# A change to a kernel

A Trainium2 kernel in raw Bass for eight cores. Each change is traced through the code before it is run; then its result is given, and at the end why.

## The inputs

The reference program's inputs, by name, type and shape, before any split over the cores:

~~~text
L0_attn_a_x: float32 [8, 2048, 1024]
L0_attn_a_Wq: float32 [1024, 1024]
L0_attn_a_Wk: float32 [1024, 1024]
L0_attn_a_Wv: float32 [1024, 1024]
L0_attn_b_norm1_w: float32 [1024]
L0_attn_b_Wq: float32 [1024, 1024]
L0_attn_b_Wk: float32 [1024, 1024]
L0_attn_b_Wv: float32 [1024, 1024]
L0_attn_b_beta_w: float32 [1024, 1]
L0_attn_b_beta_b: float32 [1]
L0_attn_b_Wo: float32 [1024, 1024]
L0_attn_b_alpha_logit: float32 [1024]
L0_attn_b_norm2_w: float32 [1024]
L0_attn_b_w_gate: float32 [1024, 2048]
L0_attn_b_w_up: float32 [1024, 2048]
L0_attn_b_w_down: float32 [2048, 1024]
L0_ffn_w_router: float32 [1024]
L0_ffn_W1: float32 [1024, 4096]
L0_ffn_b1: float32 [4096]
L0_ffn_W2: float32 [4096, 1024]
L0_ffn_b2: float32 [1024]
~~~

## The kernel

This version passes the check below. Parts that the changes do not touch are left out, as marked.

~~~python
import numpy as np
import ml_dtypes
from contextlib import ExitStack
import concourse.bass as bass
import concourse.mybir as mybir
from concourse.bass_utils import run_bass_kernel_spmd
F32 = mybir.dt.float32
BF16 = mybir.dt.bfloat16
I32 = mybir.dt.int32
AF = mybir.ActivationFunctionType
ALU = mybir.AluOpType
AX = mybir.AxisListType.X
BF = ml_dtypes.bfloat16
P = 128
B = 8
T = 2048
D = 1024
# ... lines 18 to 22 left out
ND = D // P
# ... lines 24 to 30 left out
def build_consts():
    c = {}
    c['ident16'] = np.eye(P, dtype=np.float32).astype(BF)
    c['ident32'] = np.eye(P, dtype=np.float32)
    c['ones32'] = np.ones((P, P), dtype=np.float32)
    jj = np.arange(P)[:, None]
    ii = np.arange(P)[None, :]
    c['mask_jle'] = (jj <= ii).astype(np.float32).astype(BF)
    c['mask_gt'] = (jj > ii).astype(np.float32).astype(BF)
    c['mask_jlt'] = (jj < ii).astype(np.float32).astype(BF)
    c['ones16'] = np.ones((P, 1), dtype=np.float32).astype(BF)
    tok = np.arange(P)[:, None] + P * np.arange(NT)[None, :]
    c['nlater'] = (T - 1 - tok).astype(np.float32)
    c['tokbig'] = (2 * T + tok).astype(np.float32)
    c['lane16'] = np.tile(np.arange(P, dtype=np.float32), (P, 1)).astype(BF)
    perm = np.zeros((P, 32), dtype=np.float32)
    perm[:, 0:8] = np.arange(8)
    perm[:, 8:15] = P * np.arange(1, 8)
# ... lines 49 to 55 stand in the diff
    c['mean_scale'] = np.tile(np.array(mean_scale, dtype=np.float32), (P, 1))
    return c
SIGNALS = [
    [('a_wv0', 16), ('ab_xrl0', 64), ('ab_m_dmm', 64)],
    [('ab_m_lst', 3)],
# ... lines 61 to 95 left out
    [('a_xadd1', 64), ('ab_wo_ld', 16), ('ab_wg1', 16)],
    [('a_xadd2', 48), ('ab_wq_ld', 16), ('ab_wu1', 16)],
    [('a_xadd3', 48)],
    [('a_xlast', 32)],
    [('a_xsum', 2)],
# ... lines 101 to 110 stand in the diff
    [('ab_uev1', 16)],
    [('ab_omm', 16)],
    [('ab_oev', 16)],
    [('ab_xl', 16)],
    [('ab_xin0', 32)],
# ... lines 116 to 172 left out
    [('ab_xst1', 16)],
    [('ab_xst2', 16)],
    [('ab_xst3', 16)],
    [('zrow', 16)],
    [('v0_ldw1', 64), ('v1_ldw1', 64)],
# ... lines 178 to 184 stand in the diff
class Mem:
    def __init__(self, nc, es):
        self.nc = nc
        self.es = es
    def sb(self, name, shape, dtype):
        return self.es.enter_context(self.nc.sbuf_tensor(name, list(shape), dtype))
    def ps(self, name, shape, dtype=F32):
        return self.es.enter_context(self.nc.psum_tensor(name, list(shape), dtype))
def build_nc():
# ... lines 194 to 196 left out
    wD = {}
    for nm, shape in [('aWq', [D, D]), ('aWk', [D, D]), ('aWv', [D, D]), ('f_router', [1, D]), ('fW1', [D, FF]), ('fb1', [P, FF // P]), ('fW2', [FF, D]), ('fb2', [1, D]), ('b_n1', [P, D // P]), ('bWq', [D, D]), ('bWk', [D, D]), ('bWv', [D, D]), ('b_betaw', [P, D // P]), ('b_betab', [1, 1]), ('bWo', [D, D]), ('b_alpha', [P, D // P]), ('b_n2', [P, D // P]), ('b_gate', [D, HID]), ('b_up', [D, HID]), ('b_down', [HID, D])]:
        wD[nm] = nc.dram_tensor(nm, shape, F32, kind='ExternalInput').ap()
    cD = {}
    for nm, arr in consts.items():
        dt = BF16 if arr.dtype == BF else F32
        cD[nm] = nc.dram_tensor('c_' + nm, list(arr.shape), dt, kind='ExternalInput').ap()
# ... lines 204 to 209 left out
    with es:
        b = Mem(nc, es)
        emit(b, consts, cD, wD, x_all, out, sel_dram, upd_dram, y_dram)
    return nc
def emit(b, consts, cD, wD, x_all, out, sel_dram, upd_dram, y_dram):
# ... lines 215 to 223 left out
    def sem(name):
        return handles[name]
    def at(name, count):
        return bases[name] + count
# ... lines 228 to 233 left out
    cS = {}
    for nm, arr in consts.items():
        dt = BF16 if arr.dtype == BF else F32
        cS[nm] = b.sb('cs_' + nm, arr.shape, dt)
# ... lines 238 to 263 left out
    def at_kib(name, shape, dtype, kib):
        return nc.alloc_sbuf_tensor_at(name, list(shape), dtype, offset=arena + int(kib * 1024))
# ... lines 266 to 273 left out
    r_bcs = [at_kib('r_bc', (P, D), F32, 120), at_kib('r_bc1', (P, D), F32, 130.25)]
# ... lines 275 to 294 left out
    def center_router(v, r_bc):
        v.tensor_reduce(out=m_red[:, 0:1], in_=r_bc[:, :], axis=AX, op=ALU.add)
        v.drain()
        v.tensor_scalar(out=m_red[:, 0:1], in0=m_red[:, 0:1], scalar1=-1.0 / D, scalar2=None, op0=ALU.mult)
        v.drain()
        v.tensor_scalar(out=r_bc[:, :], in0=r_bc[:, :], scalar1=m_red[:, 0:1], scalar2=None, op0=ALU.add)
        v.drain()
    def router_dot_tile(v, inv, tt, i):
        v.scalar_tensor_tensor(out=dot_scrs[inv][i % 2], in0=x_tok[:, tt * D:(tt + 1) * D], scalar=1.0, in1=r_bcs[inv][:, :],
                               op0=ALU.mult, op1=ALU.mult, accum_out=m_dot[:, tt:tt + 1])
        if i % 2 == 1:
            v.drain()
    def emit_attn_a():
# ... lines 308 to 349 left out
        def attn_a_sync(s):
            s.dma_start(out=upd_dram.ap()[0:1, :], in_=cD['zrow']).then_inc(sem('zrow'), 16)
            for h in range(4):
                s.dma_start(out=wv32[:, 2 * h * D:2 * (h + 1) * D].rearrange('p (k n) -> p k n', k=2),
                            in_=wD['aWv'].rearrange('(k p) n -> p k n', p=P)[:, 2 * h:2 * h + 2, :]).then_inc(sem(f'a_wv{h}'), 16)
# ... lines 355 to 373 left out
        def attn_a_gpsimd(g):
# ... lines 375 to 377 left out
            for nm in consts:
                g.dma_start(out=cS[nm][:, :], in_=cD[nm]).then_inc(sem('ld_c'), 16)
            g.wait_ge(sem('a_wvmm'), at('a_wvmm', 1))
            g.dma_start(out=wq16[:, :].rearrange('p (k n) -> p k n', k=ND),
                        in_=wD['aWq'].rearrange('(k p) n -> p k n', p=P)).then_inc(sem('a_wq'), 16)
            for gi in range(NGRP):
                g.wait_ge(sem('a_coef'), at('a_coef', gi + 1))
                for j in range(4):
# ... lines 386 to 390 left out
                    g.tensor_scalar(out=diag_of(n), in0=cS['ident32'][:, :], scalar1=coef[:, n:n + 1], scalar2=1.0,
                                    op0=ALU.mult, op1=ALU.mult).then_inc(sem('a_diag'), 1)
                if gi == NGRP - 2:
                    g.wait_ge(sem('a_ymm'), at('a_ymm', ymm_no(4 * (NT - 2) + 3)))
                    g.wait_ge(sem('a_z'), at('a_z', NT - 1))
                    g.dma_start(out=wk16[:, :].rearrange('p (k n) -> p k n', k=ND),
                                in_=wD['aWk'].rearrange('(k p) n -> p k n', p=P)).then_inc(sem('a_wk'), 16)
            g.wait_ge(sem('a_ytr'), at('a_ytr', NT))
            g.dma_start(out=r_bcs[0][:, :], in_=wD['f_router'][0, :].partition_broadcast(P)).then_inc(sem('v0_ldr'), 16)
            g.dma_start(out=b2_bcs[0][:, :], in_=wD['fb2'][0, :].partition_broadcast(P)).then_inc(sem('v0_ldb2'), 16)
            g.dma_start(out=fb1_s[:, :], in_=wD['fb1']).then_inc(sem('ld_fb1'), 16)
            for i in range(NT - 2):
# ... lines 403 to 407 left out
                g.dma_start(out=x_tok[:, tt * D:(tt + 1) * D], in_=x_all[0, tt * P:(tt + 1) * P, :],
                            accum_op=ALU.add).then_inc(sem(f'a_xadd{i % 4}'), 16)
# ... lines 410 to 412 left out
            g.dma_start(out=mod_buf[0]['w1'][:, :].rearrange('p (k n) -> p k n', k=ND),
                        in_=wD['fW1'].rearrange('(k p) n -> p k n', p=P)[:, :, 0:D]).then_inc(sem('v0_ldw1'), 16)
        @blk.scalar
        def attn_a_scalar(s):
# ... lines 417 to 441 left out
            def z_scale(tt):
# ... lines 443 to 446 left out
                s.activation(out=z_of(tt), in_=x_tile(n), func=AF.Identity, scale=coef[:, n:n + 1]).then_inc(sem('a_z'), 1)
# ... lines 448 to 489 left out
        def attn_a_tensor(t):
            t.wait_ge(sem('ld_c'), at('ld_c', total('ld_c')))
# ... lines 492 to 568 left out
        def attn_a_vector(v):
# ... lines 570 to 591 left out
            def coefs(gi):
# ... lines 593 to 601 left out
                v.tensor_tensor(out=coef[:, c0:c0 + 4], in0=dotw[:, c0:c0 + 4], in1=inv8[:, c0:c0 + 4],
                                op=ALU.mult).then_inc(sem('a_coef'), 1)
# ... lines 604 to 630 left out
            v.wait_ge(sem('ld_c'), at('ld_c', total('ld_c')))
# ... lines 632 to 664 left out
            for c in range(ND):
                sc = s_fm[:, (c % 2) * T:(c % 2 + 1) * T]
                v.wait_ge(sem('a_mmm'), at('a_mmm', c + 1))
                v.tensor_tensor_scan(out=sc[:, 1:T], data0=decay[:, 1:T], data1=mps[c % 2][:, 1:T], initial=0.0,
                                     op0=ALU.mult, op1=ALU.add).then_inc(sem('a_scan'), 1)
# ... lines 670 to 672 left out
                for side in range(2):
                    tt = c + side * (NT // 2)
                    v.tensor_tensor(out=x_tok[:, tt * D:(tt + 1) * D], in0=x_tok[:, tt * D:(tt + 1) * D],
                                    in1=sc[:, side::2], op=ALU.mult).then_inc(sem('a_prod'), 1)
# ... lines 677 to 681 left out
            for side in range(2):
                tt = ND - 1 + side * (NT // 2)
                v.tensor_tensor(out=x_tok[:, tt * D:(tt + 1) * D], in0=x_tok[:, tt * D:(tt + 1) * D],
                                in1=x_last[:, side * D:(side + 1) * D], op=ALU.add).then_inc(sem('a_xsum'), 1)
# ... lines 686 to 737 left out
    def norm_scales(v, g):
# ... lines 739 to 744 left out
        v.scalar_tensor_tensor(out=bsc[:, 4 * g:4 * g + 4], in0=mean4, scalar=-1.0, in1=ab_sq8[:, 8 * g + 4:8 * g + 8],
                               op0=ALU.mult, op1=ALU.mult).then_inc(sem('ab_asc'), 1)
    def emit_mod(inv):
        V = f'v{inv}_'
# ... lines 749 to 777 left out
        def mod_gpsimd(g):
# ... lines 779 to 785 left out
            if inv == 0:
                g.dma_start(out=w2[:, :].rearrange('p (k n) -> p k n', k=ND),
                            in_=wD['fW2'].rearrange('(k p) n -> p k n', p=P)[:, 0:ND, :]).then_inc(sem(V + 'ldw2'), 16)
            for q in range(1, NQ4):
                g.wait_ge(sem(V + 'h1mm'), at(V + 'h1mm', up0[q]))
                g.dma_start(out=w1[:, :].rearrange('p (k n) -> p k n', k=ND),
                            in_=wD['fW1'].rearrange('(k p) n -> p k n', p=P)[:, :, q * D:(q + 1) * D]).then_inc(sem(V + 'ldw1'), 16)
                g.wait_ge(sem(V + 'h2mm'), at(V + 'h2mm', 16 * q))
                g.dma_start(out=w2[:, :].rearrange('p (k n) -> p k n', k=ND),
                            in_=wD['fW2'].rearrange('(k p) n -> p k n', p=P)[:, q * ND:(q + 1) * ND, :]).then_inc(sem(V + 'ldw2'), 16)
                if inv == 0 and q == 1:
                    g.dma_start(out=bwk[:, :].rearrange('p (k n) -> p k n', k=ND), in_=wD['bWk'].rearrange('(k p) n -> p k n', p=P)).then_inc(sem('ab_wk_ld'), 16)
                    g.dma_start(out=n1w, in_=wD['b_n1']).then_inc(sem('ab_vecs'), 16)
                    g.dma_start(out=n2w, in_=wD['b_n2']).then_inc(sem('ab_vecs'), 16)
                    g.dma_start(out=alph, in_=wD['b_alpha']).then_inc(sem('ab_vecs'), 16)
                    g.dma_start(out=btw, in_=wD['b_betaw']).then_inc(sem('ab_vecs'), 16)
                    g.dma_start(out=swv_tmp[0:1, 0:1], in_=wD['b_betab']).then_inc(sem('ab_vecs'), 16)
                if inv == 0 and q == 2:
                    g.wait_ge(sem(V + 'h2ev'), at(V + 'h2ev', 16))
                    g.dma_start(out=bwv[:, :].rearrange('p (k n) -> p k n', k=ND), in_=wD['bWv'].rearrange('(k p) n -> p k n', p=P)).then_inc(sem('ab_wv_ld'), 16)
            if inv == 0:
                g.wait_ge(sem('zrow'), at('zrow', 16))
                g.wait_ge(sem(V + 'gidx'), at(V + 'gidx', 1))
                for tt in range(NT):
# ... lines 810 to 814 left out
                    g.indirect_dma_start(out=x_tok[:, tt * D:(tt + 1) * D], out_offset=None, in_=upd_dram.ap()[0:1 + P * min(tt + 1, 8), :],
                                         in_offset=bass.IndirectOffsetOnAxis(idx_add[:, tt:tt + 1], axis=0), bounds_check=bcz_reg,
                                         oob_is_err=True, compute_op=ALU.add).then_inc(sem(f'ab_xin{tt // 2}'), 16)
            else:
                g.wait_ge(sem(V + 'xst'), at(V + 'xst', 64))
                for rt in range(8):
                    g.wait_ge(sem(V + 'h2ev'), at(V + 'h2ev', 48 + 2 * rt + 2))
                    g.indirect_dma_start(out=out, out_offset=bass.IndirectOffsetOnAxis(idx_sel[:, rt:rt + 1], axis=0),
                                         in_=acc[:, rt * D:(rt + 1) * D], in_offset=None, bounds_check=bc2_reg, oob_is_err=True,
                                         compute_op=ALU.add).then_inc(sem(V + 'sadd'), 16)
# ... lines 825 to 847 left out
        def mod_vector(v):
# ... lines 849 to 858 left out
            v.tensor_tensor(out=m_score[:, :], in0=m_dot[:, :], in1=st['rstd'][:, :], op=ALU.mult).then_inc(sem(V + 'score'), 1)
            v.scalar_tensor_tensor(out=st['nmr'][:, :], in0=ag2[:, 0::2], scalar=mean_f, in1=st['rstd'][:, :], op0=ALU.mult, op1=ALU.mult)
            v.tensor_scalar(out=st['rstd1'][:, :], in0=st['rstd'][:, :], scalar1=1.0, scalar2=None, op0=ALU.add).then_inc(sem(V + 'nmr'), 1)
            v.drain()
            v.memset(rk[:, 0:256], 0.0)
            def score_diag(g):
                v.tensor_tensor(out=sdg[:, g * 512:(g + 1) * 512].rearrange('p (q t) -> p q t', q=4),
                                in0=cS['ident32'][:, :].unsqueeze(1).to_broadcast([P, 4, P]),
                                in1=m_score[:, 4 * g:4 * g + 4].unsqueeze(2).to_broadcast([P, 4, P]), op=ALU.mult).then_inc(sem(V + 'sdiag'), 1)
# ... lines 868 to 879 left out
            def rank_finish():
# ... lines 881 to 889 left out
                v.tensor_tensor_scan(out=m_cum[:, 1:NT], data0=cS['ones32'][:, 0:NT - 1], data1=m_flag[:, 0:NT - 1],
                                     initial=0.0, op0=ALU.mult, op1=ALU.add).then_inc(sem(V + 'flag'), 1)
                v.scalar_tensor_tensor(out=m_nb[:, :], in0=m_flag[:, :], scalar=0.0, in1=cS['tokbig'][:, :], op0=ALU.is_equal, op1=ALU.mult)
            def token_rows():
# ... lines 894 to 915 left out
                if inv == 0:
                    v.scalar_tensor_tensor(out=idx_add[:, :], in0=pos[:, 0:NT], scalar=1.0, in1=m_flag[:, :],
                                           op0=ALU.add, op1=ALU.mult).then_inc(sem(V + 'gidx'), 1)
# ... lines 919 to 936 left out
            for m in range(64):
# ... lines 938 to 943 left out
                if q == 0:
                    v.tensor_tensor(out=a_, in0=h2ps[m % 4][:, :], in1=b2_bc[:, h * 512:(h + 1) * 512],
                                    op=ALU.add).then_inc(sem(V + 'h2ev'), 1)
                else:
                    if q == 1 and h == 0:
                        v.wait_ge(sem(V + 'scl'), at(V + 'scl', rt + 1))
                    v.scalar_tensor_tensor(out=a_, in0=h2ps[m % 4][:, :], scalar=w_sel[:, rt:rt + 1], in1=a_,
                                           op0=ALU.mult, op1=ALU.add).then_inc(sem(V + 'h2ev'), 1)
# ... lines 952 to 954 left out
        def mod_scalar(s):
# ... lines 956 to 964 left out
            for tt in range(NT):
                s.activation(out=x_tok[:, tt * D:(tt + 1) * D], in_=x_tok[:, tt * D:(tt + 1) * D], func=AF.Identity,
                             scale=st['rstd1'][:, tt:tt + 1], bias=st['nmr'][:, tt:tt + 1]).then_inc(sem(V + 'xln'), 1)
            s.wait_ge(sem('ld_fb1'), at('ld_fb1', 16))
            for q, u, ft, r0, w in ((q, u, *unit) for q in range(NQ4) for u, unit in enumerate(ups[q])):
# ... lines 970 to 975 left out
                if q == 1 and u >= 8:
                    rt = u - 8
                    s.wait_ge(sem(V + 'h2ev'), at(V + 'h2ev', 2 * rt + 2))
                    s.activation(out=acc[:, rt * D:(rt + 1) * D], in_=acc[:, rt * D:(rt + 1) * D], func=AF.Identity,
                                 scale=w_sel[:, rt:rt + 1]).then_inc(sem(V + 'scl'), 1)
        @blk.tensor
        def mod_tensor(t):
# ... lines 983 to 986 left out
            def score_rows(g):
                t.wait_ge(sem(V + 'sdiag'), at(V + 'sdiag', 4 - g))
                t.matmul(bc[:, g * 512:(g + 1) * 512], lhsT=cS['ones32'][:, :], rhs=sdg[:, g * 512:(g + 1) * 512],
                         start=True, stop=True).then_inc(sem(V + 'bc'), 1)
            score_rows(3)
            for J in range(NT - 1, -1, -1):
# ... lines 993 to 996 left out
                for I in range(J, NT):
                    ii = t.matmul(rk[:, J * 16 + I:J * 16 + I + 1], lhsT=cmp_[:, c0 + (I - J) * P:c0 + (I - J + 1) * P],
                                  rhs=cS['ones16'][:, :], start=True, stop=True)
                ii.then_inc(sem(V + 'rks'), 1)
            t.wait_ge(sem(V + 'flag'), at(V + 'flag', 1))
            t.matmul(pos[:, 0:NT], lhsT=cS['mask_jlt'][:, :], rhs=m_flag[:, :], start=True, stop=False)
            t.matmul(pos[:, 0:NT], lhsT=cS['ones32'][:, :], rhs=m_cum[:, :], start=False, stop=True).then_inc(sem(V + 'pos'), 1)
# ... lines 1004 to 1009 left out
            def sel_transpose(c):
# ... lines 1011 to 1013 left out
                for dt in range(ND):
                    ii = t.transpose(out=selps[c % 2][:, dt * P:(dt + 1) * P], in_=sel_tok[:, c * SELW + dt * P:c * SELW + (dt + 1) * P],
                                     identity=cS['ident16'][:, :])
# ... lines 1017 to 1051 left out
    def m_group_sums(v, lo, hi):
# ... lines 1053 to 1056 left out
        v.tensor_tensor(out=ab_ms[:, lo:hi], in0=ag2[:, 2 * lo:2 * hi:2], in1=ag2[:, 2 * lo:2 * hi:2], op=ALU.mult)
        v.drain()
        v.scalar_tensor_tensor(out=ab_ms[:, lo:hi], in0=ag2[:, 2 * lo + 1:2 * hi:2], scalar=1e-06, in1=ab_ms[:, lo:hi],
                               op0=ALU.add, op1=ALU.add)
# ... lines 1061 to 1066 left out
    def m_normalize(s, tt):
        if tt >= 2:
            s.wait_ge(sem('ab_m_htr'), at('ab_m_htr', tt - 1))
        s.activation(out=m_rot[tt % 2][:, :], in_=x_tok[:, tt * D:(tt + 1) * D], func=AF.Identity,
                     scale=ab_rstd[:, tt:tt + 1]).then_inc(sem('ab_m_hem'), 1)
    def m_transpose(t, tt):
# ... lines 1073 to 1075 left out
        for dt in range(ND):
            ii = t.transpose(out=mtr[tt % 2][:, dt * P:(dt + 1) * P], in_=m_rot[tt % 2][:, dt * P:(dt + 1) * P],
                             identity=cS['ident16'][:, :])
        ii.then_inc(sem('ab_m_htr'), 1)
    def m_evict(v, tt):
        v.wait_ge(sem('ab_m_htr'), at('ab_m_htr', tt + 1))
        sb, tl = divmod(tt, 4)
        v.tensor_tensor(out=xfm16[:, sb * 4096:(sb + 1) * 4096].rearrange('p (dt t) -> p dt t', dt=ND)[:, :, tl * P:(tl + 1) * P],
                        in0=mtr[tt % 2][:, :].rearrange('p (dt t) -> p dt t', dt=ND),
                        in1=n2w.unsqueeze(2).to_broadcast([P, ND, P]), op=ALU.mult).then_inc(sem('ab_m_hev'), 1)
    def emit_attnb():
        V = 'ab_'
        NSB = 4
        SROWS = NT // 2
        v_fm = at_kib('v_fm', (P, ND * T), BF16, 0)
        q_fm = at_kib('q_fm', (P, ND * T), BF16, 0)
        u_tok = at_kib('u_tok', (P, NT * D), BF16, 98)
# ... lines 1093 to 1121 left out
        def w_ps(i, h):
            return bank[2 * (i % 2) + h]
# ... lines 1124 to 1127 left out
        def first_of(i):
            return i // SROWS * SROWS
# ... lines 1130 to 1141 left out
        def tiles_of(I):
            lst = []
            for j in range(first_of(4 * I), 4 * I + 4):
                if j < 4 * I + 3:
                    lst.append(('g', I, j))
                lst.append(('q', I, j))
            return lst
        def row_tiles(i):
            I, il = divmod(i, 4)
            if I + 1 >= NSB:
                return []
            lst = tiles_of(I + 1)
# ... lines 1154 to 1162 stand in the diff
        order = tiles_of(0) + [x for i in range(NT) for x in row_tiles(i)]
        place = {x: sum(side_of(*y) == side_of(*x) for y in order[:n]) for n, x in enumerate(order)}
        def tile_no(kind, I, j):
            return place[kind, I, j]
        M_TILES = {12: ((), (0, 1)), 13: ((2, 3), (4, 5)), 14: ((6, 7), (8, 9)), 15: ((10, 11), (12, 13))}
# ... lines 1168 to 1170 left out
        def attn_b_gpsimd(g):
            g.wait_ge(sem(V + 'hem'), at(V + 'hem', 4))
            g.wait_ge(sem(V + 'xst0'), at(V + 'xst0', 16))
            g.dma_start(out=bwo.rearrange('p (k n) -> p k n', k=ND), in_=wD['bWo'].rearrange('(k p) n -> p k n', p=P)).then_inc(sem(V + 'wo_ld'), 16)
            g.wait_ge(sem(V + 'hem'), at(V + 'hem', 8))
            g.wait_ge(sem(V + 'xst1'), at(V + 'xst1', 16))
            g.dma_start(out=bwq.rearrange('p (k n) -> p k n', k=ND), in_=wD['bWq'].rearrange('(k p) n -> p k n', p=P)).then_inc(sem(V + 'wq_ld'), 16)
# ... lines 1178 to 1197 left out
        def attn_b_vector(v):
            def h_evict(tt):
                v.wait_ge(sem(V + 'htr'), at(V + 'htr', tt + 1))
                sb, tl = divmod(tt, 4)
                v.tensor_tensor(out=h_fm[:, sb * 4096:(sb + 1) * 4096].rearrange('p (dt t) -> p dt t', dt=ND)[:, :, tl * P:(tl + 1) * P],
                                in0=htr[tt % 2][:, :].rearrange('p (dt t) -> p dt t', dt=ND),
                                in1=n1w.unsqueeze(2).to_broadcast([P, ND, P]), op=ALU.mult).then_inc(sem(V + 'hev'), 1)
# ... lines 1205 to 1235 left out
            v.tensor_scalar(out=ab_eb[:, :], in0=ab_asig[:, :], scalar1=-1.0, scalar2=1.0, op0=ALU.mult, op1=ALU.add)
            v.drain()
            v.wait_ge(sem(V + 'bmm'), at(V + 'bmm', 1))
            v.tensor_copy(ab_bb[:, 0:1], bank[2][:, NT:NT + 1]).then_inc(sem(V + 'bbv'), 1)
            for c in range(ND):
                v.wait_ge(sem(V + 'vmm'), at(V + 'vmm', c + 1))
                v.tensor_tensor_scan(out=v_fm[:, c * T:(c + 1) * T], data0=ab_eb[:, c:c + 1].to_broadcast([P, T]), data1=big[c % 2][:, :],
                                     initial=0.0, op0=ALU.mult, op1=ALU.add).then_inc(sem(V + 'vscan'), 1)
# ... lines 1244 to 1250 stand in the diff
            for g in range(4):
                v.wait_ge(sem(V + 'dgmm'), at(V + 'dgmm', g + 1))
                for q in range(4):
                    k = 4 * g + q
                    v.scalar_tensor_tensor(out=inv_p[:, k * P:(k + 1) * P], in0=dgram[g][:, q * P:(q + 1) * P], scalar=1.0,
                                           in1=cS['ident32'][:, :], op0=ALU.mult, op1=ALU.mult, accum_out=ab_ss[:, k:k + 1])
# ... lines 1257 to 1262 left out
            v.scalar_tensor_tensor(out=ab_negc, in0=ab_q2[:, :], scalar=-1.0, in1=ab_beta[:, :], op0=ALU.mult, op1=ALU.mult)
            v.drain()
            for k in range(NT):
                ii = v.scalar_tensor_tensor(out=inv_p[:, k * P:(k + 1) * P], in0=dgram[k // 4][:, k % 4 * P:(k % 4 + 1) * P],
                                            scalar=ab_negc[:, k:k + 1], in1=cS['mask_gt'][:, :], op0=ALU.mult, op1=ALU.mult)
# ... lines 1268 to 1270 left out
            for g, kind, lev in INV:
                cols = slice(g * 512, (g + 1) * 512)
                k = 6 * g + lev
                if kind == 'T':
                    v.wait_ge(sem(V + 'invT'), at(V + 'invT', g + 1))
                    v.tensor_copy(inv_pt, bank0h[:, :])
                    v.tensor_tensor(out=inv_mt[:, cols].rearrange('p (q t) -> p q t', q=4), in0=bank0h[:, :].rearrange('p (q t) -> p q t', q=4),
                                    in1=cS['ident16'][:, :].unsqueeze(1).to_broadcast([P, 4, P]), op=ALU.add).then_inc(sem(V + 'invTe'), 1)
# ... lines 1279 to 1284 left out
                else:
                    v.wait_ge(sem(V + 'invC'), at(V + 'invC', k))
                    v.drain()
                    v.tensor_tensor(out=inv_mt[:, cols], in0=bankC[:, :], in1=inv_mt[:, cols], op=ALU.add).then_inc(sem(V + 'invCe'), 1)
                    if lev == 6:
                        v.drain()
                        for q in range(4):
                            kk = 4 * g + q
                            ii = v.tensor_scalar(out=inv_mt[:, kk * P:(kk + 1) * P], in0=inv_mt[:, kk * P:(kk + 1) * P],
                                                 scalar1=ab_negc[:, kk:kk + 1], scalar2=None, op0=ALU.mult)
                        if g == 3:
                            ii.then_inc(sem(V + 'MT'), 1)
            def qk_evict(I, j):
# ... lines 1298 to 1301 left out
                if j >= 4 * I:
                    ii = v.tensor_tensor(out=dst[:, jj * P:(jj + 1) * P], in0=bankQ[:, jj * P:(jj + 1) * P],
                                         in1=cS['mask_jle'][:, :], op=ALU.mult)
# ... lines 1305 to 1312 left out
            def o_add(i):
                v.wait_ge(sem(V + 'xl'), at(V + 'xl', i + 1))
                v.wait_ge(sem(V + 'omm'), at(V + 'omm', i + 1))
                for h in range(2):
                    lo = i * D + h * 512
                    ii = v.tensor_tensor(out=x_tok[:, lo:lo + 512], in0=o_ps[h][:, :], in1=x_tok[:, lo:lo + 512], op=ALU.add)
                ii.then_inc(sem(V + 'oev'), 1)
            def x_stats(i):
                bn_tile_hook(v, i)
                if i in M_GROUP:
                    m_group_sums(v, *M_GROUP[i])
            for kind, I, j in tiles_of(0):
# ... lines 1325 to 1332 stand in the diff
                for kind, I, j in lst[0:2]:
                    if kind == 'q':
                        qk_evict(I, j)
                v.wait_ge(sem(V + 'umm0'), at(V + 'umm0', i + 1))
                v.tensor_copy(u_tok[:, i * D:i * D + 512], w_ps(i, 0)[:, :]).then_inc(sem(V + 'uev0'), 1)
                if i >= 1:
                    o_add(i - 1)
                later = [(I, j) for kind, I, j in lst[2:] if kind == 'q']
# ... lines 1341 to 1346 left out
                for kind, h, c in lst[2:]:
# ... lines 1348 to 1354 left out
        def attn_b_scalar(s):
            def h_tile(tt):
# ... lines 1357 to 1360 left out
                s.activation(out=m_rot[tt % 2][:, :], in_=x_tok[:, tt * D:(tt + 1) * D], func=AF.Identity,
                             scale=asc[:, tt:tt + 1], bias=bsc[:, tt:tt + 1]).then_inc(sem(V + 'hem'), 1)
            def k_evict(n):
                sb, c = divmod(n, ND)
                s.wait_ge(sem(V + 'kmm'), at(V + 'kmm', n + 1))
                s.activation(out=fm_sb(k_fm, sb, c), in_=pj[n % 4][:, :], func=AF.Identity).then_inc(sem(V + 'kev'), 1)
# ... lines 1367 to 1389 left out
            for n in range(64):
                s.wait_ge(sem(V + 'pmm'), at(V + 'pmm', n + 1))
                if n < 32:
                    tt, h = divmod(n, 2)
                    ii = s.activation(out=u_tok[:, tt * D + h * 512:tt * D + (h + 1) * 512], in_=pj[n % 4][:, :], func=AF.Identity,
                                      scale=ab_kn[:, tt:tt + 1])
                else:
                    sb, c = divmod(n - 32, ND)
                    ii = s.activation(out=fm_sb(q_fm, sb, c), in_=pj[n % 4][:, :], func=AF.Identity)
                ii.then_inc(sem(V + 'pev'), 1)
            def g_evict(I, j):
# ... lines 1401 to 1403 left out
                s.activation(out=g_tile(I, j)[:, lo:512], in_=bankG[:, lo:512], func=AF.Identity).then_inc(sem(V + 'tev0'), 1)
            def k_tok_evict(I, j):
                s.wait_ge(sem(V + 'tmm0'), at(V + 'tmm0', tile_no('k', I, j) + 1))
                s.activation(out=k_tok[:, j * D:(j + 1) * D], in_=mtr[0][:, :], func=AF.Identity).then_inc(sem(V + 'tev0'), 1)
            def s_evict(h, c):
                s.wait_ge(sem(V + 'tmm0'), at(V + 'tmm0', tile_no('s', h, c) + 1))
                s.activation(out=s_st[:, c * D + h * 512:c * D + (h + 1) * 512], in_=bankG[:, :], func=AF.Identity).then_inc(sem(V + 'tev0'), 1)
            for kind, I, j in tiles_of(0):
# ... lines 1412 to 1419 stand in the diff
                for tt in M_TILES.get(i, ((), ()))[1]:
                    m_normalize(s, tt)
                for kind, I, j in lst[0:2]:
                    if kind == 'k':
                        k_tok_evict(I, j)
                    if kind == 'g':
                        g_evict(I, j)
                s.wait_ge(sem(V + 'umm1'), at(V + 'umm1', i + 1))
                s.activation(out=u_tok[:, i * D + 512:(i + 1) * D], in_=w_ps(i, 1)[:, :], func=AF.Identity).then_inc(sem(V + 'uev1'), 1)
                s.wait_ge(sem(V + f'xrl{i % 4}'), at(V + f'xrl{i % 4}', 16 * (i // 4 + 1)))
# ... lines 1430 to 1435 stand in the diff
                        s_evict(I, j)
                for tt in M_TILES.get(i + 1, ((), ()))[0]:
                    m_normalize(s, tt)
        @blk.tensor
        def attn_b_tensor(t):
            def h_transpose(tt):
# ... lines 1442 to 1444 left out
                for dt in range(ND):
                    ii = t.transpose(out=htr[tt % 2][:, dt * P:(dt + 1) * P], in_=m_rot[tt % 2][:, dt * P:(dt + 1) * P],
                                     identity=cS['ident16'][:, :])
# ... lines 1448 to 1460 left out
            for g in range(4):
# ... lines 1462 to 1465 left out
                if g == 3:
                    t.wait_ge(sem(V + 'vecs'), at(V + 'vecs', 80))
                    ii = t.matmul(bank[2][:, NT:NT + 1], lhsT=cS['ones32'][0:1, :], rhs=swv_tmp[0:1, 0:1], start=True, stop=True)
# ... lines 1469 to 1511 left out
            def inv_piece(g, kind, lev):
# ... lines 1513 to 1515 left out
                if kind == 'T':
                    t.wait_ge(sem(V + 'P0'), at(V + 'P0', g + 1))
                    for q in range(4):
                        ii = t.transpose(out=bank0h[:, pt4[q]], in_=inv_p[:, blk4[q]], identity=cS['ident16'][:, :])
# ... lines 1520 to 1555 left out
            def k_turn(I, j):
                t.wait_ge(sem(V + 'tev0'), at(V + 'tev0', tile_no('k', I, j)))
                for dt in range(ND):
                    ii = t.transpose(out=mtr[0][:, dt * P:(dt + 1) * P], in_=fm_tile(k_fm, j, dt), identity=cS['ident16'][:, :])
                ii.then_inc(sem(V + 'tmm0'), 1)
            def s_tile(h, c):
                side = side_of('s', h, c)
                t.wait_ge(sem(V + f'tev{side}'), at(V + f'tev{side}', tile_no('s', h, c)))
                if c == 0:
                    t.wait_ge(sem(V + f'uev{h}'), at(V + f'uev{h}', SROWS))
                if h == 0 and c == 0:
                    t.wait_ge(sem(V + 'tev0'), at(V + 'tev0', tile_no('k', 1, SROWS - 1) + 1))
                for j in range(SROWS):
                    ii = t.matmul((bankG, bankQ)[side][:, :], lhsT=k_tok[:, j * D + c * P:j * D + (c + 1) * P],
                                  rhs=u_tok[:, j * D + h * 512:j * D + (h + 1) * 512], start=j == 0, stop=j == SROWS - 1)
# ... lines 1571 to 1575 left out
                    s_tile(I, j)
                else:
                    kq_tile(kind, I, j)
            def w_first(i):
                I, il = divmod(i, 4)
# ... lines 1581 to 1610 stand in the diff
                I, il = divmod(i, 4)
                if i >= 1:
                    t.wait_ge(sem(V + 'oev'), at(V + 'oev', i))
                t.wait_ge(sem(V + 'tev1'), at(V + 'tev1', tile_no('q', I, 4 * I + 3) + 1))
                for h in range(2):
                    t.wait_ge(sem(V + f'uev{h}'), at(V + f'uev{h}', i + 1))
                    if i >= SROWS:
                        for c in range(ND):
                            t.matmul(o_ps[h][:, :], lhsT=fm_tile(q_fm, i, c), rhs=s_st[:, c * D + h * 512:c * D + (h + 1) * 512],
                                     start=c == 0, stop=False)
                    for j in range(first_of(i), i + 1):
                        ii = t.matmul(o_ps[h][:, :], lhsT=qk_tile(I, j)[:, il * P:(il + 1) * P],
                                      rhs=u_tok[:, j * D + h * 512:j * D + (h + 1) * 512], start=j == 0, stop=j == i)
                ii.then_inc(sem(V + 'omm'), 1)
# ... lines 1625 to 1631 stand in the diff
                lst = row_tiles(i)
                for x in lst[0:2]:
                    side_tile(*x)
                for tt in M_TILES.get(i, ((), ()))[0]:
                    m_transpose(t, tt)
# ... lines 1637 to 1644 left out
                if i + 1 < NT:
                    I1 = (i + 1) // 4
                    if i + 1 < 4 or (i + 1) % 4:
                        t.wait_ge(sem(V + 'tev0'), at(V + 'tev0', tile_no('g', I1, 4 * I1 + 2) + 1))
                        w_first(i + 1)
                        for x in lst[2:]:
                            side_tile(*x)
                    else:
                        for x in lst[2:]:
                            side_tile(*x)
                        t.wait_ge(sem(V + 'tev0'), at(V + 'tev0', tile_no('g', I1, 4 * I1 + 2) + 1))
                        w_first(i + 1)
# ... lines 1657 to 1659 left out
    def emit_mlp():
        V = 'ab_'
# ... lines 1662 to 1664 left out
        def mlp_vector(v):
# ... lines 1666 to 1676 left out
            v.wait_ge(sem('v1_ldr'), at('v1_ldr', 16))
            center_router(v, r_bcs[1])
            for fh in range(2):
                for tb in range(NTB):
                    gidx = fh * NTB + tb
                    for ft in range(ND):
# ... lines 1683 to 1686 left out
                        ii = v.tensor_tensor(out=prod_t[:, ft * 512:(ft + 1) * 512], in0=psA[2 + ft % 2][:, 0:512], in1=gate_t[:, ft * 512:(ft + 1) * 512], op=ALU.mult)
                        ii.then_inc(sem(V + 'm_pev'), 1)
                    for ttl in range(4):
# ... lines 1690 to 1692 left out
                        for nh in range(2):
# ... lines 1694 to 1697 left out
                            v.tensor_tensor(out=xh, in0=src, in1=xh, op=ALU.add).then_inc(sem(V + 'm_xadd'), 1)
# ... lines 1699 to 1709 left out
        def mlp_scalar(s):
# ... lines 1711 to 1725 left out
            for tt in range(NT - 4, NT - 1):
# ... lines 1727 to 1729 left out
                s.activation(out=gate_t[:, 3 * D:4 * D], in_=xt, func=AF.Identity, scale=1.0 / (32.0 * D), accum_out=mean)
# ... lines 1731 to 1733 left out
                s.activation(out=mean, in_=mean, func=AF.Identity, scale=32.0).then_inc(sem(V + 'm_lst'), 1)
# ... lines 1735 to 1777 left out
        def mlp_gpsimd(g):
            def load_gate(fh):
                g.dma_start(out=wg_buf[:, :].rearrange('p (k n) -> p k n', k=ND), in_=wD['b_gate'].rearrange('(k p) n -> p k n', p=P)[:, :, fh * D:(fh + 1) * D]).then_inc(sem(V + f'wg{fh}'), 16)
            def load_up(fh):
                g.dma_start(out=wu_buf[:, :].rearrange('p (k n) -> p k n', k=ND), in_=wD['b_up'].rearrange('(k p) n -> p k n', p=P)[:, :, fh * D:(fh + 1) * D]).then_inc(sem(V + f'wu{fh}'), 16)
            def load_down(fh):
                g.dma_start(out=wd_buf[:, :].rearrange('p (k n) -> p k n', k=ND), in_=wD['b_down'].rearrange('(k p) n -> p k n', p=P)[:, fh * ND:(fh + 1) * ND, :]).then_inc(sem(V + f'wd{fh}'), 16)
            g.wait_ge(sem(V + 'omm'), at(V + 'omm', NT // 2))
            load_gate(0)
            load_up(0)
# ... lines 1788 to 1797 stand in the diff
                        in_=wD['fW2'].rearrange('(k p) n -> p k n', p=P)[:, 0:ND, :]).then_inc(sem('v1_ldw2'), 16)
            for tt in range(NT):
                if tt == NT - 4:
                    g.wait_ge(sem(V + 'm_gmm'), at(V + 'm_gmm', 8 * NTB))
                    load_gate(1)
                    g.wait_ge(sem(V + 'm_umm'), at(V + 'm_umm', 8 * NTB))
# ... lines 1804 to 1810 left out
                g.dma_start(out=x_tok[:, tt * D:(tt + 1) * D], in_=y_dram[tt * P:(tt + 1) * P, :],
                            accum_op=ALU.add).then_inc(sem(V + f'pk{tt % 4}'), 16)
# ... lines 1813 to 1815 left out
            g.dma_start(out=b2_bcs[1][:, :], in_=wD['fb2'][0, :].partition_broadcast(P)).then_inc(sem('v1_ldb2'), 16)
# ... lines 1817 to 1820 left out
def kernel(L0_attn_a_x, L0_attn_a_Wq, L0_attn_a_Wk, L0_attn_a_Wv, L0_attn_b_norm1_w, L0_attn_b_Wq, L0_attn_b_Wk, L0_attn_b_Wv, L0_attn_b_beta_w, L0_attn_b_beta_b, L0_attn_b_Wo, L0_attn_b_alpha_logit, L0_attn_b_norm2_w, L0_attn_b_w_gate, L0_attn_b_w_up, L0_attn_b_w_down, L0_ffn_w_router, L0_ffn_W1, L0_ffn_b1, L0_ffn_W2, L0_ffn_b2):
    x = np.ascontiguousarray(np.asarray(L0_attn_a_x, dtype=np.float32))
# ... lines 1823 to 1827 left out
    for nm, arr in consts.items():
        common['c_' + nm] = np.ascontiguousarray(arr)
    common['c_zrow'] = np.zeros((1, D), dtype=np.float32)
    in_maps = []
    for c in range(B):
        m = dict(common)
        m['x_all'] = np.ascontiguousarray(np.concatenate([x[c:c + 1], x[:c], x[c + 1:]]))
        in_maps.append(m)
    res = run_bass_kernel_spmd(nc, in_maps, core_ids=list(range(B)))
    return np.stack([np.asarray(res.results[c]['out']) for c in range(B)], axis=0)
~~~

## The check

Each version is built for the chip and then run in the instruction-level simulator with its race detector on. The run must end, and the outputs must be finite and agree with the reference within bounds. A version can fail by a data race, a semaphore race, a deadlock, NaN or inf, wrong values, a read of memory that it has not written, or a refusal by the build. The simulator fills memory that was never written with NaN and refuses most reads of bytes that still belong to an earlier tile. The race detector takes semaphore waits and drains, with what follows from them, as order. Queue order serves between TensorE's matmuls and transposes, except in the row-tile case below; on another engine it does not order a compute instruction's write after an earlier compute instruction's read, whatever the distance. It also counts as data races, when nothing orders them, two engines on one PSUM bank and 32-partition quadrant, reads included; two matmuls from different row tiles of one tiling mode into one bank and quadrant; and two Pool instructions in which different Q7 cores both read or both write the same 16 partitions, the cores being counted from each operand's start partition. A wait on an engine's compute instruction covers its earlier compute instructions. Most reads of SBUF or PSUM bytes last written under another tensor's name are refused, padding included.

## Change 1, to the kernel above

~~~diff
--- before.py
+++ after.py
@@ -49,7 +49,6 @@
     perm[:, 15:31] = P * np.arange(NT)
     perm[:, 31] = np.arange(P)
     c['perm'] = perm
-    c['nident16'] = (-np.eye(P, dtype=np.float32)).astype(BF)
     c['eps_ln'] = np.full((P, 1), 1e-05, dtype=np.float32)
     c['eps_rms'] = np.full((P, 1), 1e-06, dtype=np.float32)
     mean_scale = [-1.0 if bi in DVE_STATS else -32.0 for bi in range(B)]
@@ -101,10 +100,10 @@
     [('a_tstat', 15), ('ab_tev0', 36)],
     [('ab_tmm1', 32)],
     [('ab_tev1', 32)],
-    [('ab_wmm0', 16)],
-    [('ab_wmm1', 16)],
-    [('ab_wev0', 16)],
-    [('ab_wev1', 16)],
+    [('ab_wmm0', 15)],
+    [('ab_wmm1', 15)],
+    [('ab_wev0', 15)],
+    [('ab_wev1', 15)],
     [('ab_umm0', 16)],
     [('ab_umm1', 16)],
     [('ab_uev0', 16)],
@@ -178,7 +177,7 @@
     [('v0_ldw2', 64), ('v1_ldw2', 64)],
     [('v0_ldr', 16), ('v1_ldr', 16)],
     [('v0_ldb2', 16), ('v1_ldb2', 16)],
-    [('ld_c', 240)],
+    [('ld_c', 224)],
     [('ld_fb1', 16)],
     [('ab_m_pow', 1)],
 ]
@@ -1154,9 +1153,9 @@
             n = len(lst)
             lst = lst[il * n // 4:(il + 1) * n // 4]
             if i < SROWS:
-                lst = [('k', I, i)] + lst
+                lst = lst + [('k', I, i)]
             if i == SROWS - 1:
-                lst = lst + [('s', h, c) for h in range(2) for c in range(ND)]
+                lst = [lst[0], lst[2], lst[1]] + [('s', h, c) for h in range(2) for c in range(ND)]
             return lst
         def side_of(kind, I, j):
             return {'g': 0, 'k': 0, 'q': 1, 's': j % 2}[kind]
@@ -1244,7 +1243,7 @@
             v.wait_ge(sem(V + 'wo_ld'), at(V + 'wo_ld', 16))
             for dt in range(ND):
                 ii = v.tensor_scalar(out=bwo[:, dt * D:(dt + 1) * D], in0=bwo[:, dt * D:(dt + 1) * D], scalar1=ab_asig[:, dt:dt + 1],
-                                     scalar2=None, op0=ALU.mult)
+                                     scalar2=-1.0, op0=ALU.mult, op1=ALU.mult)
             ii.then_inc(sem(V + 'wos'), 1)
             for j in range(4):
                 v.wait_ge(sem(V + f'xst{j}'), at(V + f'xst{j}', 16))
@@ -1325,8 +1324,11 @@
                 if kind == 'q':
                     qk_evict(I, j)
             for i in range(NT):
-                v.wait_ge(sem(V + 'wmm0'), at(V + 'wmm0', i + 1))
-                v.tensor_copy(u_tok[:, i * D:i * D + 512], w_ps(i, 0)[:, :]).then_inc(sem(V + 'wev0'), 1)
+                if i >= 1:
+                    for h in range(2):
+                        v.wait_ge(sem(V + f'wmm{h}'), at(V + f'wmm{h}', i))
+                        uh = u_tok[:, i * D + h * 512:i * D + (h + 1) * 512]
+                        v.tensor_tensor(out=uh, in0=w_ps(i, h)[:, :], in1=uh, op=ALU.add).then_inc(sem(V + f'wev{h}'), 1)
                 lst = row_tiles(i)
                 for tt in M_TILES.get(i, ((), ()))[0]:
                     m_evict(v, tt)
@@ -1412,8 +1414,6 @@
                 if kind == 'g':
                     g_evict(I, j)
             for i in range(NT):
-                s.wait_ge(sem(V + 'wmm1'), at(V + 'wmm1', i + 1))
-                s.activation(out=u_tok[:, i * D + 512:(i + 1) * D], in_=w_ps(i, 1)[:, :], func=AF.Identity).then_inc(sem(V + 'wev1'), 1)
                 lst = row_tiles(i)
                 if i - 2 in M_GROUP:
                     m_group_root(s, *M_GROUP[i - 2])
@@ -1430,6 +1430,8 @@
                 s.activation(out=x_tok[:, i * D:(i + 1) * D], in_=x_tok[:, i * D:(i + 1) * D], func=AF.Identity, scale=ab_s1[:, i:i + 1],
                              bias=ab_nb[:, i:i + 1]).then_inc(sem(V + 'xl'), 1)
                 for kind, I, j in lst[2:]:
+                    if kind == 'k':
+                        k_tok_evict(I, j)
                     if kind == 'g':
                         g_evict(I, j)
                     if kind == 's' and j % 2 == 0:
@@ -1581,30 +1583,29 @@
                 for h in range(2):
                     if i >= 2:
                         t.wait_ge(sem(V + f'uev{h}'), at(V + f'uev{h}', i - 1))
-                    ii = t.matmul(w_ps(i, h)[:, :], lhsT=cS['nident16'][:, :], rhs=u_tok[:, i * D + h * 512:i * D + (h + 1) * 512],
-                                  start=True, stop=i == 0)
                     if i >= SROWS:
                         if i == SROWS and h == 0:
                             for side in range(2):
                                 t.wait_ge(sem(V + f'tev{side}'), at(V + f'tev{side}', tile_no('s', 1, ND - 2 + side) + 1))
                         for c in range(ND):
                             ii = t.matmul(w_ps(i, h)[:, :], lhsT=fm_tile(k_fm, i, c), rhs=s_st[:, c * D + h * 512:c * D + (h + 1) * 512],
-                                          start=False, stop=i == SROWS and c == ND - 1)
-                    if i % SROWS == 0:
+                                          start=c == 0, stop=i == SROWS and c == ND - 1)
+                    if i == SROWS:
                         ii.then_inc(sem(V + f'wmm{h}'), 1)
                     for j in range(first_of(i), i - 1):
                         t.matmul(w_ps(i, h)[:, :], lhsT=g_tile(I, j)[:, il * P:(il + 1) * P],
-                                 rhs=u_tok[:, j * D + h * 512:j * D + (h + 1) * 512], start=False, stop=False)
+                                 rhs=u_tok[:, j * D + h * 512:j * D + (h + 1) * 512], start=j == 0, stop=False)
             def w_last(i):
                 I, il = divmod(i, 4)
                 for h in range(2):
                     t.wait_ge(sem(V + f'uev{h}'), at(V + f'uev{h}', i))
                     j = i - 1
                     t.matmul(w_ps(i, h)[:, :], lhsT=g_tile(I, j)[:, il * P:(il + 1) * P],
-                             rhs=u_tok[:, j * D + h * 512:j * D + (h + 1) * 512], start=False, stop=True).then_inc(sem(V + f'wmm{h}'), 1)
+                             rhs=u_tok[:, j * D + h * 512:j * D + (h + 1) * 512], start=j == 0, stop=True).then_inc(sem(V + f'wmm{h}'), 1)
             def u_solve(i):
                 for h in range(2):
-                    t.wait_ge(sem(V + f'wev{h}'), at(V + f'wev{h}', i + 1))
+                    if i >= 1:
+                        t.wait_ge(sem(V + f'wev{h}'), at(V + f'wev{h}', i))
                     t.matmul(w_ps(i, h)[:, :], lhsT=inv_mt[:, i * P:(i + 1) * P], rhs=u_tok[:, i * D + h * 512:i * D + (h + 1) * 512],
                              start=True, stop=True).then_inc(sem(V + f'umm{h}'), 1)
             def o_row(i):
@@ -1625,7 +1626,6 @@
             for x in tiles_of(0):
                 kq_tile(*x)
             t.wait_ge(sem(V + 'MT'), at(V + 'MT', 1))
-            w_first(0)
             for i in range(NT):
                 if i % SROWS:
                     w_last(i)
@@ -1788,10 +1788,10 @@
             g.memset(half1[:, :], 0.5)
             g.drain()
             g.wait_ge(sem(V + 'omm'), at(V + 'omm', NT))
+            g.dma_start(out=r_bcs[1][:, :], in_=wD['f_router'][0, :].partition_broadcast(P)).then_inc(sem('v1_ldr'), 16)
             load_down(0)
             g.wait_ge(sem(V + 'm_ms'), at(V + 'm_ms', 5))
             g.tensor_tensor(out=ab_rstd[:, NT - 1:NT], in0=ab_ms[:, NT - 1:NT], in1=half1[:, :], op=ALU.pow).then_inc(sem(V + 'm_pow'), 1)
-            g.dma_start(out=r_bcs[1][:, :], in_=wD['f_router'][0, :].partition_broadcast(P)).then_inc(sem('v1_ldr'), 16)
             g.dma_start(out=mod_buf[1]['w1'][:, :].rearrange('p (k n) -> p k n', k=ND),
                         in_=wD['fW1'].rearrange('(k p) n -> p k n', p=P)[:, :, 0:D]).then_inc(sem('v1_ldw1'), 16)
             g.dma_start(out=mod_buf[1]['w2'][:, :].rearrange('p (k n) -> p k n', k=ND),
~~~

### Trace

1. Hunks in order.
- `nident16` leaves the consts.
- `ab_wmm0/1` and `ab_wev0/1` go from 16 to 15.
- `ld_c` goes from 240 to 224.
- `row_tiles` puts `k` last, and row 7 is reordered.
- The `bwo` scaling gains a factor of -1.0.
- Vector replaces its copy by an in-place add into `u_tok` for both halves, rows 1 to 15.
- Scalar loses its `wev1` copy and gains `k_tok_evict` in `lst[2:]`.
- `w_first` loses the identity matmul, and `w_first`, `w_last` and `u_solve` get new start flags or waits.
- `w_first(0)` is removed.
- The `r_bcs[1]` DMA on Pool moves ahead of `load_down(0)` and of the `m_ms` wait.

2. Constants. The names are ident16, ident32, ones32, mask_jle, mask_gt, mask_jlt, ones16, nlater, tokbig, lane16, perm, eps_ln, eps_rms and mean_scale: 14 remain, and 14*16 = 224. `zrow` is added apart, and `c_zrow` is set outside the loop over consts. No printed line still uses `nident16`; a use in a left-out line cannot be excluded.

3. Algebra. Before, W = -V + sum(G U), with V in `u_tok` from `pj` times `ab_kn`. Is the sign still right? `bwo` is now scaled by asig and -1.0. If `u_tok` is the product with `bwo`, it starts as -V, and W = `u_tok` + sum. `o_add` adds `o_ps` straight into `x_tok` with no later projection, so `Wo` must be folded in before, which fits. For row 0, `u_solve(0)` multiplies `inv_mt` by -V directly, where before it multiplied the evicted -V. The same values result, and negating a bf16 is exact. The projection itself is left out.

4. Legality of `tensor_scalar` with a pointer scalar1 and an immediate scalar2, mult and mult: one tensor input, an ordinary form. The new `tensor_tensor` has `w_ps` in PSUM and `uh` in SBUF. The PSUM page of the Trainium skill allows one PSUM tensor input per VectorE instruction, so this is legal. The output goes to SBUF, so no narrow PSUM write occurs.

5. Start flags, since a missing first matmul flag would accumulate on stale data.
- Row 1: `w_first(1)` has range(0, 0), so nothing is issued; `w_last(1)` has j = 0, start True, stop True.
- Row 2: `w_first` j = 0, start True; `w_last` j = 1, start False.
- Row 7: j = 0 to 5, then 6.
- Row 8: c = 0 starts, c = 7 stops; range(8, 7) is empty.
- Row 9: c = 0 starts, range(8, 8) is empty, `w_last` j = 8 with start False and stop True.
- Row 15: c = 0 starts, j = 8 to 13, then 14.
In rows 1 to 15 each W sum has exactly one start in its bank, and it comes first.

6. Counts. `wmm{h}` gets row 8 from `w_first`, and rows 1 to 7 and 9 to 15 from `w_last`: 15 in row order. Vector waits for `i` at row i: row 1 needs 1, row 8 needs 8, row 15 needs 15. `wev` likewise has 15, and `u_solve(i)` waits for `i`. These agree with SIGNALS.

7. Banks. `w_ps(i, h)` is bank 2*(i%2)+h. `w_first(i)` for i >= 2 waits `uev{h}` at i-1, so row i-2 was read out of the same bank. The Vector add of row i reads after `wmm{h}`; `u_solve(i)` rewrites that bank only after `wev{h}` at i. While Vector reads h = 0, TensorE may write h = 1: another bank. Scalar's late `uev1` of row i-1 has the other parity.

Row 1's first write to banks 2 and 3 now comes in `w_last(1)`, behind `uev{h}` at 1, later than before. For banks 0 and 1, `u_solve(0)` follows the `MT` wait, which covers Vector's earlier reads; the Scalar side is taken in the next step.

8. Who orders `u_tok`? Scalar writes -V under `pev`. Vector now reads it at row i with only a `wmm` wait. TensorE waited `tev0` for `g(0, 2)` before `w_first(1)`, and Scalar issues `g_evict` after all 64 `pev`; a wait covers earlier instructions, so `wmm` 1 carries that order. For `u_solve(0)`, the second and third `g` tile share `bankG` with the first, so a `tev0` wait belongs in `kq_tile`, which is left out; the removed `w_first(0)` stood at the same point with no wait of its own, though `u_solve(0)` is later still.

Then the write after reads: `uev0` and `uev1` overwrite the row behind `umm`, and `umm` follows `wev`. The Vector page of the Trainium skill denies only that the DRAIN makes a same-engine read-after-write safe; here the order goes round by semaphores. No TensorE read of row i precedes the in-place write any more.

9. Side tiles. tiles_of(1) has 15, slices 3, 4, 4, 4; tiles_of(2) has 7, slices 1, 2, 2, 2.
- Row 0: [g0, q0 | g1, k0].
- Row 1: [q1, g2 | q2, g3, k1].
- Row 3: [q5, g6 | q6, q7, k3].
- Row 4: [g8, k4].
- Row 5: [q8, g9 | k5].
- Row 6: [q9, g10 | k6].
- Row 7: [q10, q11, k7] becomes [q10, k7 | q11, s...].
Scalar handles `k` and `g` in list order in both loops, TensorE issues in the same order, and `place` is computed from the same lists. Totals: side 0 is 20 g + 8 k + 8 s = 36, side 1 is 24 q + 8 s = 32. These match `tev0` and `tmm1`.

10. Could a moved tile deadlock? In row 4, `k4` waits for g8's eviction, and Scalar evicts g8 first. In row 1, g2 waits for k0, evicted by Scalar at the end of its row 0, which needs `umm1` 1 and `xrl`, both earlier. `s_tile(0, 0)` waits for k7, evicted in `lst[0:2]` of row 7. `w_first(8)` waits for the last `s` evictions, done by Scalar and Vector in row 7 before their row 8. `w_first(4)` waits for g6, in row 3's first pair. No cycle appears.

11. Earlier evictions over a live buffer? q(1, 0) and g(2, 9) move up within their row. g(2, 9) at row 5 comes after Scalar's `umm1` of row 4, which follows `w_last(3)`. The layout of `g_tile` is left out, but that covers a two-buffer reuse. q(1, 0) is the first use for its I.

12. The moved router load writes 130.25 to 134.25 KiB. It lies above `u_tok` (98 to 130). The remaining wait is `omm` at NT, which covers all TensorE reads through `o_row(15)` and what those waited for. What it no longer covers is Vector and Scalar work between `omm` 16 and `m_ms` 5, such as `o_add(15)` and the statistics. Those printed touch, among others, `x_tok`, `o_ps`, `ab_ms` and `ag2`, and in `m_evict` also `mtr`, `xfm16` and `n2w`. `gate_t`, whose printed uses come later, lives on through the MLP while the router row must survive for the later dots, so an overlap there would already clash. The rest of the map is left out. `v1_ldr` keeps one increment of 16.

13. Weighing. No certain fault is found. The riskiest new access is Vector's in-place add on `u_tok`, closed by `v.wait_ge(sem(V + f'wmm{h}'), ...)` with the `wev` wait in `u_solve`. The remaining doubt is the occupant of 130.25 KiB after `omm` 16. The forecast is a pass.

Verdict before the run: it passes the check (chance of passing: 78 in 100).

### Result

The version passed the check. It also gave the right result on a Trainium2 chip.

## Why change 1 passed

A near version deadlocked:

~~~text
DeadlockException: Deadlock detected!
simulate(): machine quiescent with 5 timeline(s) still parked — deadlock:
  Core 0: ACT waits for PE, PE waits for ACT.
  Core 0: ACT is stuck at I-6631 (EventSemaphore, just before kernel.py:1406): a_prod (Sem135) is 22 and must be >= 23. PE I-8810 (Matmult, kernel.py:1554) would add 1, but comes 8 instructions after I-8802, where PE is stuck; 29 more instructions would add to it.
  Core 0: PE is stuck at I-8802 (EventSemaphore, just before kernel.py:1554): a_tstat (Sem142) is 20 and must be >= 21. ACT I-6632 (Activation, kernel.py:1406) would add 1, but comes 1 instruction after I-6631, where ACT is stuck; 24 more instructions would add to it.
[cut]
~~~

From that version to this one:

~~~diff
--- before.py
+++ after.py
@@ -1431,4 +1431,6 @@
                              bias=ab_nb[:, i:i + 1]).then_inc(sem(V + 'xl'), 1)
                 for kind, I, j in lst[2:]:
+                    if kind == 'k':
+                        k_tok_evict(I, j)
                     if kind == 'g':
                         g_evict(I, j)
~~~

`row_tiles` now puts `('k', I, i)` last, so `k` lands in `lst[2:]` in rows 0 to 3, 5 and 6. Row 4, `[g8, k4]`, and the reordered row 7 keep it in `lst[0:2]`. TensorE issues every tile of the list. Scalar must therefore evict each `k` at the same place, and the added `if kind == 'k': k_tok_evict(I, j)` does so.

The near version lacks that line, and its message fits by count. `ab_tev0` follows 15 counts of `a_tstat`. A value of 20 means five evictions: three of I = 0, then g(1,0) and g(1,1). TensorE needs 21, the sixth, before g(1,2), which has place 6; that sixth is k0. `ab_tmm0` likely follows 16 counts of `a_prod`: 22 is six tiles done, k0 included, and Scalar, past k0, waits at 23 for g(1,2). The "24 more" also fits: 36 less six skipped `k` is 30, less five done and the stuck one.

The rule stands in the printed waits of `k_turn` and `s_tile`, and the message shows it for g(1,2): a side-0 tile waits until as many evictions as its `place` are done, so every tile issued needs its eviction in list order. The rest of the change holds likewise: in rows 1 to 15 each W sum gets one start in its bank, and the in-place add waits on `wmm{h}` and releases `u_solve` through `wev{h}`.

The trace in hindsight. Steps 9 and 10 decided it: step 10 puts k0 "at the end of its row 0" on Scalar, ahead of g2, which is the very eviction the near version lacks. 

Step 11 is incomplete: g(1,2), g(1,4), g(1,6) and g(2,10) also move from `lst[2:]` into the first pair. Step 13 ranked the `u_tok` add above the eviction order.

Steps 3, 8, 11 and 12 rested on left-out lines: the projection, the wait in `kq_tile`, the `g_tile` layout and the occupant at 130.25 KiB. The near message shows TensorE held on `tev0` before a tile's matmul, supporting step 8. The pass finds no fault for the rest in the simulator, and the chip run gave right values.

To carry over. When tiles are reordered in a list that several engines walk in slices, check that each consumer loop handles every kind that can now fall in its slice, because a skipped eviction stalls the shared count.
